# A change to a kernel

A Trainium2 kernel in raw Bass. Each change is traced through the code before it is run; then its result is given, and at the end why.

## The kernel

This version passes the check below. Parts that the changes do not touch are left out, as marked.

~~~python
import concourse.bass as bass
from concourse import mybir
from contextlib import ExitStack
def attention_channel_mix_block(nc, y, wq, bq, wk, bk, wv, bv, wo, bo, w_r, w_k, w_v, mu_r, mu_k, out):
    f32, f32r = mybir.dt.float32, mybir.dt.float32r
    ALU, ACT = mybir.AluOpType, mybir.ActivationFunctionType
    B, T, C = y.shape
    P = 128
    KC = C // P
    TG = 4
    GW = TG * P
    GB = T // GW
# ... lines 13 to 18 stand in the diff
    def width(G, c, p):
        return (p + 1) * P if c == G % GB else GW
    y_t = y.rearrange("b (n p) c -> p (b n) c", p=P)
    out_t = out.rearrange("b (n p) c -> p (b n) c", p=P)
    ctx = ExitStack()
    with ctx:
        def sb(name, shape, dt=f32):
            return ctx.enter_context(nc.sbuf_tensor(name, shape, dt))
        def sem(name):
            return ctx.enter_context(nc.semaphore(name))
        x_in = sb("x_in", [P, 2, TG, C])
        xhat = sb("xhat", [P, TG, C])
# ... lines 31 to 37 stand in the diff
        e_row = sb("e_row", [P, T])
        DIAG = [P * (p * (p + 1) // 2) for p in range(TG + 1)]
        e_diag = sb("e_diag", [P, DIAG[TG]])
        e_col = sb("e_col", [P, TG])
        prob = sb("prob", [P, 2, GW])
        pT_hi, pT_lo = sb("pT_hi", [P, 2, GW], f32r), sb("pT_lo", [P, 2, GW], f32r)
        hT = sb("hT", [P, 2, KC, GW + 1])
# ... lines 45 to 50 stand in the diff
        ffn_hi, ffn_lo = sb("ffn_hi", [P, 3, KC, C], f32r), sb("ffn_lo", [P, 3, KC, C], f32r)
        cols = sb("cols", [P, 8, KC])
        BQ, BK, BV, MU_R, MU_K, OM_R, OM_K = range(7)
        smalls = sb("smalls", [P, 8])
        bkq = sb("bkq", [P, KC])
        e_const = sb("e_const", [P, 1])
        b_out = sb("b_out", [P, C])
        ident = sb("ident", [P, P])
        minus_half = sb("minus_half", [P, TG])
        stats = sb("stats", [P, TG, 6])
        mean_var = sb("mean_var", [P, TG, 2])
        var_eps = sb("var_eps", [P, TG])
        rstd = sb("rstd", [P, TG])
        stats2 = sb("stats2", [P, TG, 6])
        mean_var2 = sb("mean_var2", [P, TG, 2])
        var_eps2 = sb("var_eps2", [P, TG])
        rstd2 = sb("rstd2", [P, TG])
        row_max = sb("row_max", [P, 2, TG])
        neg_max = sb("neg_max", [P, TG])
        alpha = sb("alpha", [P, TG])
        row_sum = sb("row_sum", [P, TG])
        part_sum = sb("part_sum", [P, TG])
        inv_sum = sb("inv_sum", [P, TG])
        raw_k, raw_q = h_out[:, 0:2, :], h_out[:, 2:4, :]
        raw_v, raw_o = x1[:, 0:2, :], x1[:, 2:4, :]
        raw_ffn = mix[:, 0:3, :].rearrange("p m (k c) -> p m k c", k=KC)
# ... lines 77 to 101 stand in the diff
        def store(sp, G):
            for i in range(2):
                sp.wait_ge(out_ready, 2 * G + i + 1)
                t = G * TG + 2 * i
                sp.dma_start(out_t[:, t:t + 2, :], h_out[:, 2 * i:2 * i + 2, :]).then_inc(stored, 16)
        @block.sync
        def _(sp):
            sp.dma_start(raw_k, halves(wk)).then_inc(w_loaded, 16)
            sp.dma_start(raw_q, halves(wq)).then_inc(w_loaded, 16)
            sp.dma_start(x_in[:, 0], y_t[:, 0:TG, :]).then_inc(x_loaded[0], 16)
# ... lines 112 to 123 left out
            store(sp, NG - 1)
            sp.wait_ge(stored, 32 * NG)
        @block.gpsimd
        def _(pool):
            g = nc.gpsimd
            g.memset(ident[:], 0.0).then_inc(const_ready, 1)
            g.memset(minus_half[:], -0.5).then_inc(const_ready, 1)
# ... lines 131 to 155 stand in the diff
                    w = (p + 1) * P
# ... lines 157 to 178 stand in the diff
            a = nc.scalar
            with nc.allow_non_contiguous_dma(reason="vectors of 256 numbers, once"):
                for i, vec in enumerate((bq, bk, bv, mu_r, mu_k)):
                    sc.dma_start(cols[:, i, :], vec.rearrange("(k p) -> p k", p=P)).then_inc(col_loaded, 16)
            for i, (dst, src) in enumerate(((wkT, bank_g[0]), (wqT, bank_g[1]), (wvT, bank_s[0]))):
                sc.wait_ge(fold_ready, i + 1)
                a.activation(dst, src[:].rearrange("p (k c) -> p k c", k=KC), ACT.Copy).then_inc(fold_moved, 1)
            def high(dst, src, done, **kw):
                a.activation(dst, src, ACT.Copy, **kw).then_inc(done, 1)
# ... lines 188 to 190 left out
            def kT_part(G, h):
                sc.wait_ge(kT_ready, KC * G + h + 1)
                if G == 0 and h == 0:
                    sc.wait_ge(fold_split, 3)
                g0 = (G % GB) * GW
                a.activation(kT_hi[:, h, g0:g0 + GW], bank_s[h][:], ACT.Identity, bias=bkq[:, h:h + 1]).then_inc(kT_high, 1)
            def v_part(G, t):
                sc.wait_ge(v_ready, TG * G + t + 1)
                high(v_hi[:, (G % GB) * TG + t, :], (bank_p + bank_o)[t][:, 0:C], v_high)
# ... lines 200 to 206 stand in the diff
            high(wkq_hi[:], bank_s[1][:].rearrange("p (k c) -> p k c", k=KC), fold_moved, scale=SCALE)
            sc.wait_ge(fold_ready, 5)
            for h in range(KC):
                high(wvo_hi[:, h, 0:C], (bank_o[0], bank_o[1])[h][:, 0:C], fold_moved)
            sc.wait_ge(fold_ready, 6)
            high(wvo_hi[:, :, C:C + 1], bank_p[0][:, 0:KC].rearrange("p (k a) -> p k a", a=1), fold_moved, scale=SCALE)
            for h in range(KC):
                kT_part(0, h)
# ... lines 215 to 251 stand in the diff
                def mu_part(j):
                    h, mu = j % KC, (MU_K, MU_R)[j // KC]
                    sc.wait_ge(hT_copied, KC * G + h + 1)
                    high(mix[:, j], hT[:, G % 2, h, 1:GW + 1], mu_done, scale=cols[:, mu, h:h + 1])
                def mix_part(j):
                    sc.wait_ge(mixed, 2 * KC * G + j + 1)
                    high(mix_hi[:, j], mix[:, j], mix_high)
# ... lines 259 to 311 stand in the diff
            def kT_part(G, h):
                dve.wait_ge(kT_high, KC * G + h + 1)
                g0 = (G % GB) * GW
                v.scalar_tensor_tensor(kT_lo[:, h, g0:g0 + GW], bank_s[h][:], bkq[:, h:h + 1],
                                       kT_hi[:, h, g0:g0 + GW].bitcast(f32), ALU.add, ALU.subtract).then_inc(kT_split, 1)
            def v_part(G, t):
                dve.wait_ge(v_high, TG * G + t + 1)
                bank, tile = (bank_p + bank_o)[t], (G % GB) * TG + t
                last = v.tensor_scalar(e_col[:, t:t + 1], bank[:, C:C + 1], e_const[:, 0:1], None, ALU.add)
# ... lines 321 to 331 stand in the diff
            for h in range(KC):
                xT_part(0, h)
            dve.wait_ge(fold_moved, 4)
            v.scalar_tensor_tensor(wkq_lo[:], bank_s[1][:].rearrange("p (k c) -> p k c", k=KC), SCALE,
                                   wkq_hi[:].bitcast(f32), ALU.mult, ALU.subtract).then_inc(fold_split, 1)
            dve.wait_ge(fold_moved, 6)
            for h in range(KC):
                last = v.tensor_tensor(wvo_lo[:, h, 0:C], bank_o[h][:, 0:C], wvo_hi[:, h, 0:C].bitcast(f32), ALU.subtract)
            dve.wait_ge(fold_moved, 7)
            v.scalar_tensor_tensor(wvo_lo[:, :, C:C + 1], bank_p[0][:, 0:KC].rearrange("p (k a) -> p k a", a=1), SCALE,
                                   wvo_hi[:, :, C:C + 1].bitcast(f32), ALU.mult, ALU.subtract).then_inc(fold_split, 1)
            v.tensor_scalar(e_const[:], bank_p[0][:, 2 * KC:2 * KC + 1], SCALE, None, ALU.mult)
            v.tensor_scalar(bkq[:], bank_p[0][:, KC:2 * KC], SCALE, None, ALU.mult).then_inc(fold_split, 1)
            dve.wait_ge(fold_ready, 7)
            v.tensor_tensor(b_out[:], bank_p[1][:, 0:C], bo_rows, ALU.add).then_inc(bias_ready, 1)
            for h in range(KC):
# ... lines 348 to 436 stand in the diff
                    v.scalar_tensor_tensor(mix[:, j], hT[:, G % 2, h, 0:GW], cols[:, om, h:h + 1], mix[:, j],
                                           ALU.mult, ALU.add).then_inc(mixed, 1)
# ... lines 439 to 455 stand in the diff
            mm = nc.tensor.matmul
            def product(dst, parts):
                last = None
                for n, (a_hi, a_lo, b_hi, b_lo) in enumerate(parts):
                    end = n == len(parts) - 1
                    mm(dst, a_hi, b_hi, start=n == 0, stop=False)
                    mm(dst, a_hi, b_lo, start=False, stop=False)
                    last = mm(dst, a_lo, b_hi, start=False, stop=end)
                return last
# ... lines 465 to 471 stand in the diff
                    for t in range(TG):
                        last = nc.tensor.transpose(bank_g[h][:, t * P:(t + 1) * P], xhat[:, t, h * P:(h + 1) * P], ident[:])
                    last.then_inc(xT_ready, 1)
            def kT(G):
                pe.wait_ge(xT_split, KC * (G + 1))
                for h in range(KC):
                    project(bank_s[h][:], wkq_hi, wkq_lo, slice(h * P, (h + 1) * P), xT_hi, xT_lo).then_inc(kT_ready, 1)
            def vv(G):
                if G > 0:
                    pe.wait_ge(o_added, FIRST[G])
                for t in range(TG):
                    rows = slice(t * P, (t + 1) * P)
                    product((bank_p + bank_o)[t][:, 0:C + 2],
                            [(xT_hi[:, k, rows], xT_lo[:, k, rows], wvo_hi[:, k, :], wvo_lo[:, k, :]) for k in range(KC)])\
# ... lines 486 to 530 stand in the diff
                for d in range(KC):
                    for k in range(KC):
                        last = nc.tensor.transpose(bank[:, d * C + k * P:d * C + (k + 1) * P], raw[:, k, d * P:(d + 1) * P], ident[:])
                last.then_inc(fold_ready, 1)
            pe.wait_ge(fold_moved, 3)
            xT(0)
            for h in range(KC):
                for d in range(KC):
                    last = mm(bank_s[1][:, h * C:(h + 1) * C], wkT[:, d, h * P:(h + 1) * P], wqT[:, d, :], start=d == 0, stop=d == KC - 1)
# ... lines 540 to 545 left out
            for dst, left, vec in ((0, wkT, BQ), (KC, wqT, BK)):
                for h in range(KC):
                    for d in range(KC):
                        last = mm(bank_p[0][:, dst + h:dst + h + 1], left[:, d, h * P:(h + 1) * P], cols[:, vec, d:d + 1],
                                  start=d == 0, stop=d == KC - 1)
            for d in range(KC):
                last = mm(bank_p[0][:, 2 * KC:2 * KC + 1], cols[:, BK, d:d + 1].to_broadcast([P, P]), cols[:, BQ, d:d + 1],
                          start=d == 0, stop=d == KC - 1)
            last.then_inc(fold_ready, 1)
            for d in range(KC):
                last = mm(bank_p[1][:, 0:C], cols[:, BV, d:d + 1].to_broadcast([P, P]), raw_o[:, d, :], start=d == 0, stop=d == KC - 1)
            last.then_inc(fold_ready, 1)
            pe.wait_ge(fold_split, 1)
            kT(0)
            pe.wait_ge(fold_split, 3)
# ... lines 561 to 570 stand in the diff
                                                   raw_ffn[:, i, d, k * P:(k + 1) * P], ident[:])
# ... lines 572 to 622 stand in the diff
_INS = ["L0_attn_y_all", "L0_attn_Wq", "L0_attn_bq", "L0_attn_Wk", "L0_attn_bk", "L0_attn_Wv", "L0_attn_bv", "L0_attn_Wo",
        "L0_attn_bo", "L0_ffn_W_r", "L0_ffn_W_k", "L0_ffn_W_v", "L0_ffn_mu_r", "L0_ffn_mu_k"]
def kernel(**inputs):
# ... lines 626 to 640 left out
~~~

## The check

Each version is built for the chip and then run in the instruction-level simulator with its race detector on. The run must end, and the outputs must be finite and agree with the reference within bounds. A version can fail by a data race, a semaphore race, a deadlock, NaN or inf, wrong values, a read of memory that it has not written, or a refusal by the build. The simulator fills memory that was never written with NaN and refuses most reads of bytes that still belong to an earlier tile.

## Change 1, to the kernel above

~~~diff
--- before.py
+++ after.py
@@ -13,6 +13,7 @@
     NG = B * GB
     SCALE = float(C) ** -0.5
     MASKED = -3.0e38
+    FFN_SCALE = (1.0, 1.0, 0.5)
     EPS = 1e-5
     STEPS = [[(c, p) for c in range(g + 1) for p in range(TG)] for g in (G % GB for G in range(NG))]
     FIRST = [sum(len(s) for s in STEPS[:G]) for G in range(NG + 1)]
@@ -31,7 +32,7 @@
         o_sum = sb("o_sum", [P, TG, C])
         x1 = sb("x1", [P, TG, C])
         h_out = sb("h_out", [P, TG, C])
-        sig = sb("sig", [P, TG, C])
+        gate = sb("gate", [P, TG, C])
         xT_hi, xT_lo = sb("xT_hi", [P, KC, GW], f32r), sb("xT_lo", [P, KC, GW], f32r)
         kT_hi, kT_lo = sb("kT_hi", [P, KC, T], f32r), sb("kT_lo", [P, KC, T], f32r)
         v_hi, v_lo = sb("v_hi", [P, T // P, C], f32r), sb("v_lo", [P, T // P, C], f32r)
@@ -45,6 +46,7 @@
         mix = sb("mix", [P, 2 * KC, GW])
         mix_hi, mix_lo = sb("mix_hi", [P, 2 * KC, GW], f32r), sb("mix_lo", [P, 2 * KC, GW], f32r)
         act = sb("act", [P, KC, GW])
+        relu = sb("relu", [P, GW])
         act_hi, act_lo = sb("act_hi", [P, KC, GW], f32r), sb("act_lo", [P, KC, GW], f32r)
         wkq_hi, wkq_lo = sb("wkq_hi", [P, KC, C], f32r), sb("wkq_lo", [P, KC, C], f32r)
         wvo_hi, wvo_lo = sb("wvo_hi", [P, KC, C + 2], f32r), sb("wvo_lo", [P, KC, C + 2], f32r)
@@ -77,25 +79,25 @@
         wkT = act[:, 0, :].rearrange("p (k c) -> p k c", k=KC)
         wqT = act[:, 1, :].rearrange("p (k c) -> p k c", k=KC)
         wvT = prob[:, 1, :].rearrange("p (k c) -> p k c", k=KC)
-        bo_rows = sig[:, 0, :]
+        bo_rows = gate[:, 0, :]
         bank_s, bank_p, bank_o, bank_g = [
             [ctx.enter_context(nc.psum_tensor(f"{n}{i}", [P, GW], f32)) for i in range(2)] for n in ("S", "PT", "O", "G")]
-        ffn_bank = (bank_g[1], bank_s[0], bank_s[1])
+        ffn_bank = (bank_g[0], bank_g[1], bank_g[0])
         x_loaded = [sem(f"x_loaded{i}") for i in range(2)]
         (w_loaded, col_loaded, ffn_loaded, stored, const_ready, fold_ready, fold_moved, fold_split,
          bias_ready, ffn_ready, ffn_high, ffn_split, om_ready, stat1, var1_ready, eps1_ready, rstd1_ready, xhat_ready, xb_ready,
          xT_ready, xT_high, xT_split, kT_ready, kT_high, kT_split, v_ready, v_high, v_split, ecol_ready,
          e_ready, e_copied, mask_ready, s_ready, s_used, nmax_ready, exp_done, alpha_done, pT_ready, pT_high,
          pT_split, sum_done, inv_ready, o_ready, o_added, x1_ready, stat2, var2_ready, eps2_ready, rstd2_ready,
-         h_ready, hT_ready, hT_copied, prev_ready, mu_done, mixed, mix_high, mix_split, k_ready, k_relu,
-         squared, act_high, act_split, r_ready, r_exp, sig_plus, sig_ready, ff_ready, ff_used, out_ready) = [sem(n) for n in (
+         h_ready, hT_ready, hT_copied, prev_ready, mu_done, mixed, mix_high, xk_split, xr_split, k_ready, k_relu,
+         squared, act_high, act_split, r_ready, gate_ready, ff_ready, ff_used, out_ready) = [sem(n) for n in (
             "w_loaded col_loaded ffn_loaded stored const_ready fold_ready fold_moved fold_split "
             "bias_ready ffn_ready ffn_high ffn_split om_ready stat1 var1_ready eps1_ready rstd1_ready xhat_ready xb_ready "
             "xT_ready xT_high xT_split kT_ready kT_high kT_split v_ready v_high v_split ecol_ready "
             "e_ready e_copied mask_ready s_ready s_used nmax_ready exp_done alpha_done pT_ready pT_high "
             "pT_split sum_done inv_ready o_ready o_added x1_ready stat2 var2_ready eps2_ready rstd2_ready "
-            "h_ready hT_ready hT_copied prev_ready mu_done mixed mix_high mix_split k_ready k_relu "
-            "squared act_high act_split r_ready r_exp sig_plus sig_ready ff_ready ff_used out_ready").split()]
+            "h_ready hT_ready hT_copied prev_ready mu_done mixed mix_high xk_split xr_split k_ready k_relu "
+            "squared act_high act_split r_ready gate_ready ff_ready ff_used out_ready").split()]
         block = ctx.enter_context(nc.Block())
         def halves(w):
             return w.rearrange("(k p) c -> p k c", p=P)
@@ -131,25 +133,29 @@
             pool.wait_ge(const_ready, 2)
             g.affine_select(out=ident[:], in_=ident[:], compare_op=ALU.not_equal, fill=1.0, base=0,
                             pattern=[[-1, P]], channel_multiplier=1).then_inc(const_ready, 1)
-            def rsqrt(mv, ve, rs, ready, eps_done, done, G):
-                pool.wait_ge(ready, G + 1)
-                g.tensor_scalar(ve[:], mv[:, :, 1], EPS, None, ALU.add).then_inc(eps_done, 1)
-                pool.wait_ge(eps_done, G + 1)
-                g.tensor_tensor(rs[:], ve[:], minus_half[:], ALU.pow).then_inc(done, 1)
+            def rsqrt(mv, ve, rs, ready, eps_done, done, count, tiles):
+                pool.wait_ge(ready, count)
+                g.tensor_scalar(ve[:, tiles], mv[:, tiles, 1], EPS, None, ALU.add).then_inc(eps_done, 1)
+                pool.wait_ge(eps_done, count)
+                g.tensor_tensor(rs[:, tiles], ve[:, tiles], minus_half[:, tiles], ALU.pow).then_inc(done, 1)
+            def rsqrt1(G):
+                rsqrt(mean_var, var_eps, rstd, var1_ready, eps1_ready, rstd1_ready, G + 1, slice(0, TG))
+            def rsqrt2(G, p):
+                rsqrt(mean_var2, var_eps2, rstd2, var2_ready, eps2_ready, rstd2_ready, TG * G + p + 1, slice(p, p + 1))
             def add_bias(G):
-                pool.wait_ge(xhat_ready, G + 1)
+                pool.wait_ge(xhat_ready, TG * (G + 1))
                 pool.wait_ge(bias_ready, 1)
                 for t in range(TG):
                     last = g.tensor_tensor(x_in[:, G % 2, t, :], x_in[:, G % 2, t, :], b_out[:], ALU.add)
                 last.then_inc(xb_ready, 1)
-            rsqrt(mean_var, var_eps, rstd, var1_ready, eps1_ready, rstd1_ready, 0)
+            rsqrt1(0)
             add_bias(0)
             def add_and_release(G):
                 for i in range(2):
                     pool.wait_ge(ff_used, 2 * G + i + 1)
                     s = slice(2 * i, 2 * i + 2)
                     g.tensor_tensor(h_out[:, s, :], h_out[:, s, :], x1[:, s, :], ALU.add).then_inc(out_ready, 1)
-            for G in range(NG):
+            def masks(G):
                 pool.wait_ge(e_copied, G + 1)
                 e0 = (G % GB) * GW
                 for p in range(TG):
@@ -157,22 +163,22 @@
                     g.affine_select(out=e_diag[:, DIAG[p]:DIAG[p] + w], in_=e_row[:, e0:e0 + w],
                                     compare_op=ALU.is_ge, fill=MASKED, base=p * P,
                                     pattern=[[-1, w]], channel_multiplier=1).then_inc(mask_ready, 1)
+            masks(0)
+            for G in range(NG):
                 if G > 0:
                     add_and_release(G - 1)
                 if G + 1 < NG:
-                    rsqrt(mean_var, var_eps, rstd, var1_ready, eps1_ready, rstd1_ready, G + 1)
+                    rsqrt1(G + 1)
                     add_bias(G + 1)
-                rsqrt(mean_var2, var_eps2, rstd2, var2_ready, eps2_ready, rstd2_ready, G)
-                for j in range(2 * KC):
+                for p in range(TG):
+                    rsqrt2(G, p)
+                if G + 1 < NG:
+                    masks(G + 1)
+                for h in range(KC):
+                    j = KC + h
                     pool.wait_ge(mix_high, 2 * KC * G + j + 1)
                     g.tensor_tensor(mix_lo[:, j], mix[:, j], mix_hi[:, j].bitcast(f32), ALU.subtract)\
-                        .then_inc(mix_split, 1)
-                for h in range(KC):
-                    pool.wait_ge(act_high, KC * G + h + 1)
-                    g.tensor_tensor(act[:, h], act[:, h], act[:, h], ALU.mult).then_inc(squared, 1)
-                    pool.wait_ge(squared, KC * G + h + 1)
-                    g.tensor_tensor(act_lo[:, h], act[:, h], act_hi[:, h].bitcast(f32), ALU.subtract)\
-                        .then_inc(act_split, 1)
+                        .then_inc(xr_split, 1)
             add_and_release(NG - 1)
         @block.scalar
         def _(sc):
@@ -200,7 +206,21 @@
             def e_part(G):
                 sc.wait_ge(e_ready, G + 1)
                 g0 = (G % GB) * GW
-                high(e_row[:, g0:g0 + GW], bank_g[0][:], e_copied)
+                high(e_row[:, g0:g0 + GW], bank_p[0][:], e_copied)
+            def exps(G, i):
+                c, p = STEPS[G][i]
+                w, s = width(G, c, p), FIRST[G] + i
+                sc.wait_ge(nmax_ready, s + 1)
+                acc = row_sum if c == 0 else part_sum
+                a.activation(prob[:, s % 2, 0:w], prob[:, s % 2, 0:w], ACT.Exp, bias=neg_max[:, p:p + 1],
+                             accum_out=acc[:, p:p + 1]).then_inc(exp_done, 1)
+                if c > 0:
+                    a.activation(alpha[:, p:p + 1], row_max[:, (c - 1) % 2, p:p + 1], ACT.Exp,
+                                 bias=neg_max[:, p:p + 1])
+            def pT_part(G, i):
+                w, s = width(G, *STEPS[G][i]), FIRST[G] + i
+                sc.wait_ge(pT_ready, s + 1)
+                high(pT_hi[:, s % 2, 0:w], bank_p[s % 2][:, 0:w], pT_high)
             for h in range(KC):
                 xT_part(0, h)
             sc.wait_ge(fold_ready, 4)
@@ -215,37 +235,27 @@
             for t in range(TG):
                 v_part(0, t)
             e_part(0)
+            exps(0, 0)
+            exps(0, 1)
             for i in range(3):
                 sc.wait_ge(ffn_ready, i + 1)
-                high(ffn_hi[:, i], ffn_bank[i][:].rearrange("p (k c) -> p k c", k=KC), ffn_high)
+                high(ffn_hi[:, i], ffn_bank[i][:].rearrange("p (k c) -> p k c", k=KC), ffn_high, scale=FFN_SCALE[i])
             for G in range(NG):
-                steps, base = STEPS[G], FIRST[G]
-                n = len(steps)
+                n = len(STEPS[G])
                 for i in range(n + 1):
-                    if i < n:
-                        c, p = steps[i]
-                        w = width(G, c, p)
-                        s = base + i
-                        sc.wait_ge(nmax_ready, s + 1)
-                        acc = row_sum if c == 0 else part_sum
-                        a.activation(prob[:, s % 2, 0:w], prob[:, s % 2, 0:w], ACT.Exp, bias=neg_max[:, p:p + 1],
-                                     accum_out=acc[:, p:p + 1]).then_inc(exp_done, 1)
-                        if c > 0:
-                            a.activation(alpha[:, p:p + 1], row_max[:, (c - 1) % 2, p:p + 1], ACT.Exp,
-                                         bias=neg_max[:, p:p + 1])
                     if i == n and G + 1 < NG:
                         xT_part(G + 1, 0)
                     if i >= 1:
-                        c, p = steps[i - 1]
-                        w = width(G, c, p)
-                        s = base + i - 1
-                        sc.wait_ge(pT_ready, s + 1)
-                        high(pT_hi[:, s % 2, 0:w], bank_p[s % 2][:, 0:w], pT_high)
+                        pT_part(G, i - 1)
                     if i == n and G + 1 < NG:
                         xT_part(G + 1, 1)
+                    if 2 <= i < n:
+                        exps(G, i)
                 if G + 1 < NG:
                     for h in range(KC):
                         kT_part(G + 1, h)
+                    for t in range(TG):
+                        v_part(G + 1, t)
                 for h in range(KC):
                     sc.wait_ge(hT_ready, KC * G + h + 1)
                     high(hT[:, G % 2, h, 1:GW + 1], bank_g[h][:], hT_copied)
@@ -259,53 +269,54 @@
                 mu_part(0)
                 mu_part(1)
                 if G + 1 < NG:
-                    v_part(G + 1, 0)
-                    v_part(G + 1, 1)
+                    e_part(G + 1)
                 mix_part(0)
                 mix_part(1)
-                if G + 1 < NG:
-                    v_part(G + 1, 2)
-                    v_part(G + 1, 3)
                 mu_part(2)
                 mu_part(3)
                 if G + 1 < NG:
-                    e_part(G + 1)
+                    exps(G + 1, 0)
                 mix_part(2)
+                if G + 1 < NG:
+                    exps(G + 1, 1)
                 mix_part(3)
                 for h in range(KC):
                     sc.wait_ge(k_ready, KC * G + h + 1)
-                    a.activation(act[:, h], bank_s[h][:], ACT.Relu).then_inc(k_relu, 1)
+                    a.activation(relu[:], bank_g[h][:], ACT.Relu).then_inc(k_relu, 1)
                     sc.wait_ge(k_relu, KC * G + h + 1)
-                    a.activation(act_hi[:, h], act[:, h], ACT.Square).then_inc(act_high, 1)
+                    a.activation(act[:, h], relu[:], ACT.Square).then_inc(squared, 1)
+                    sc.wait_ge(squared, KC * G + h + 1)
+                    high(act_hi[:, h], act[:, h], act_high)
                 for i in range(2):
                     sc.wait_ge(r_ready, 2 * G + i + 1)
-                    a.activation(sig[:, 2 * i:2 * i + 2, :], bank_g[i][:].rearrange("p (t c) -> p t c", c=C),
-                                 ACT.Exp, scale=-1.0).then_inc(r_exp, 1)
+                    a.activation(gate[:, 2 * i:2 * i + 2, :], bank_o[i][:].rearrange("p (t c) -> p t c", c=C),
+                                 ACT.Tanh, scale=0.5).then_inc(gate_ready, 1)
         @block.vector
         def _(dve):
             v = nc.vector
             def low(dst, src, hi, done):
                 v.tensor_tensor(dst, src, hi.bitcast(f32), ALU.subtract).then_inc(done, 1)
-            def norm_stats(src, st, mv, t):
-                v.bn_stats(st[:, t, :], src).then_inc(stat1 if st is stats else stat2, 1)
-            def aggregate(st, mv, stat, done, G):
-                dve.wait_ge(stat, TG * (G + 1))
+            def ln1_stats(G, t):
+                if t == 0:
+                    dve.wait_ge(x_loaded[G % 2], 16 * (G // 2 + 1))
+                v.bn_stats(stats[:, t, :], x_in[:, G % 2, t, :]).then_inc(stat1, 1)
+            def ln1_variance(G):
+                dve.wait_ge(stat1, TG * (G + 1))
                 for t in range(TG):
-                    last = v.bn_aggr(mv[:, t, :], st[:, t, :])
-                last.then_inc(done, 1)
-            def ln1(G, part):
-                if part == 0:
-                    dve.wait_ge(x_loaded[G % 2], 16 * (G // 2 + 1))
-                    for t in range(TG):
-                        v.bn_stats(stats[:, t, :], x_in[:, G % 2, t, :]).then_inc(stat1, 1)
-                if part == 1:
-                    aggregate(stats, mean_var, stat1, var1_ready, G)
-                if part == 2:
+                    last = v.bn_aggr(mean_var[:, t, :], stats[:, t, :])
+                last.then_inc(var1_ready, 1)
+            def ln1_apply(G, t):
+                if t == 0:
                     dve.wait_ge(rstd1_ready, G + 1)
-                    for t in range(TG):
-                        last = v.tensor_scalar(xhat[:, t, :], x_in[:, G % 2, t, :], mean_var[:, t, 0:1],
-                                               rstd[:, t:t + 1], ALU.subtract, ALU.mult)
-                    last.then_inc(xhat_ready, 1)
+                v.tensor_scalar(xhat[:, t, :], x_in[:, G % 2, t, :], mean_var[:, t, 0:1], rstd[:, t:t + 1],
+                                ALU.subtract, ALU.mult).then_inc(xhat_ready, 1)
+            def ln1_plan(n):
+                if n == TG:
+                    return {0: [(ln1_stats, 0), (ln1_stats, 1)], 1: [(ln1_stats, 2), (ln1_stats, 3), (ln1_variance,)],
+                            2: [(ln1_apply, 0), (ln1_apply, 1)], 3: [(ln1_apply, 2), (ln1_apply, 3)]}
+                plan = {t: [(ln1_stats, t)] for t in range(TG)}
+                plan[TG - 1] += [(ln1_variance,)]
+                return plan | {TG + t: [(ln1_apply, t)] for t in range(TG)}
             def xT_part(G, h):
                 dve.wait_ge(xT_high, KC * G + h + 1)
                 low(xT_lo[:, h], bank_g[h][:], xT_hi[:, h], xT_split)
@@ -321,11 +332,13 @@
                 if t == TG - 1:
                     last.then_inc(ecol_ready, 1)
                 low(v_lo[:, tile, :], bank[:, 0:C], v_hi[:, tile, :], v_split)
-            ln1(0, 0)
-            ln1(0, 1)
+            for t in range(TG):
+                ln1_stats(0, t)
+            ln1_variance(0)
             v.memset(wvo_hi[:, :, C:C + 2].bitcast(f32), 0.0).then_inc(om_ready, 1)
             v.memset(wvo_lo[:, :, C:C + 2].bitcast(f32), 0.0).then_inc(om_ready, 1)
-            ln1(0, 2)
+            for t in range(TG):
+                ln1_apply(0, t)
             dve.wait_ge(col_loaded, 80)
             v.tensor_scalar(cols[:, OM_R:OM_K + 1, :], cols[:, MU_R:MU_K + 1, :], -1.0, 1.0, ALU.mult, ALU.add)\
                 .then_inc(om_ready, 1)
@@ -348,89 +361,104 @@
                 kT_part(0, h)
             for t in range(TG):
                 v_part(0, t)
+            def scores(G, i):
+                c, p = STEPS[G][i]
+                w, s = width(G, c, p), FIRST[G] + i
+                if c == G % GB:
+                    dve.wait_ge(mask_ready, TG * G + p + 1)
+                    e_s = e_diag[:, DIAG[p]:DIAG[p] + w]
+                else:
+                    e_s = e_row[:, c * GW:c * GW + w]
+                dve.wait_ge(s_ready, s + 1)
+                before = MASKED if c == 0 else row_max[:, (c - 1) % 2, p:p + 1]
+                v.tensor_tensor_reduce(out=prob[:, s % 2, 0:w], in0=bank_s[s % 2][:, 0:w], in1=e_s, scale=1.0,
+                                       scalar=before, op0=ALU.add, op1=ALU.max,
+                                       accum_out=row_max[:, c % 2, p:p + 1]).then_inc(s_used, 1)
+                dve.wait_ge(s_used, s + 1)
+                v.tensor_scalar(neg_max[:, p:p + 1], row_max[:, c % 2, p:p + 1], -1.0, None, ALU.mult)\
+                    .then_inc(nmax_ready, 1)
+            def pT_part(G, i):
+                c, p = STEPS[G][i]
+                w, s = width(G, c, p), FIRST[G] + i
+                dve.wait_ge(pT_high, s + 1)
+                low(pT_lo[:, s % 2, 0:w], bank_p[s % 2][:, 0:w], pT_hi[:, s % 2, 0:w], pT_split)
+                if c > 0:
+                    v.scalar_tensor_tensor(row_sum[:, p:p + 1], row_sum[:, p:p + 1], alpha[:, p:p + 1],
+                                           part_sum[:, p:p + 1], ALU.mult, ALU.add).then_inc(sum_done, 1)
+            def o_part(G, i):
+                c, p = STEPS[G][i]
+                s = FIRST[G] + i
+                o = bank_o[s % 2][:, 0:C]
+                dve.wait_ge(o_ready, s + 1)
+                if c == 0:
+                    v.tensor_copy(o_sum[:, p, :], o).then_inc(o_added, 1)
+                else:
+                    v.scalar_tensor_tensor(o_sum[:, p, :], o_sum[:, p, :], alpha[:, p:p + 1], o,
+                                           ALU.mult, ALU.add).then_inc(o_added, 1)
+                if c == G % GB:
+                    v.reciprocal(inv_sum[:, p:p + 1], row_sum[:, p:p + 1]).then_inc(inv_ready, 1)
+                    dve.wait_ge(inv_ready, TG * G + p + 1)
+                    dve.wait_ge(o_added, s + 1)
+                    if p == 0:
+                        dve.wait_ge(xb_ready, G + 1)
+                        if G > 0:
+                            dve.wait_ge(out_ready, 2 * G)
+                    v.scalar_tensor_tensor(x1[:, p, :], o_sum[:, p, :], inv_sum[:, p:p + 1],
+                                           x_in[:, G % 2, p, :], ALU.mult, ALU.add).then_inc(x1_ready, 1)
+                    dve.wait_ge(x1_ready, TG * G + p + 1)
+                    v.bn_stats(stats2[:, p, :], x1[:, p, :]).then_inc(stat2, 1)
+                    dve.wait_ge(stat2, TG * G + p + 1)
+                    v.bn_aggr(mean_var2[:, p, :], stats2[:, p, :]).then_inc(var2_ready, 1)
+            def h_part(G, p):
+                dve.wait_ge(rstd2_ready, TG * G + p + 1)
+                if G > 0 and p == 0:
+                    dve.wait_ge(stored, 32 * G)
+                v.tensor_scalar(h_out[:, p, :], x1[:, p, :], mean_var2[:, p, 0:1], rstd2[:, p:p + 1],
+                                ALU.subtract, ALU.mult).then_inc(h_ready, 1)
+            def out_part(G):
+                dve.wait_ge(gate_ready, 2 * (G + 1))
+                for i in range(2):
+                    dve.wait_ge(ff_ready, 2 * G + i + 1)
+                    v.scalar_tensor_tensor(h_out[:, 2 * i:2 * i + 2, :].rearrange("p t c -> p (t c)"),
+                                           gate[:, 2 * i:2 * i + 2, :].rearrange("p t c -> p (t c)"), 1.0, bank_g[i][:],
+                                           ALU.add, ALU.mult).then_inc(ff_used, 1)
+            scores(0, 0)
+            scores(0, 1)
             for i in range(3):
                 dve.wait_ge(ffn_high, i + 1)
-                low(ffn_lo[:, i], ffn_bank[i][:].rearrange("p (k c) -> p k c", k=KC), ffn_hi[:, i], ffn_split)
-            def out_part(G):
-                for i in range(2):
-                    dve.wait_ge(ff_ready, 2 * G + i + 1)
-                    dve.wait_ge(sig_ready, 2 * G + i + 1)
-                    v.tensor_tensor(h_out[:, 2 * i:2 * i + 2, :], bank_g[i][:].rearrange("p (t c) -> p t c", c=C),
-                                    sig[:, 2 * i:2 * i + 2, :], ALU.mult).then_inc(ff_used, 1)
+                v.scalar_tensor_tensor(ffn_lo[:, i], ffn_bank[i][:].rearrange("p (k c) -> p k c", k=KC), FFN_SCALE[i],
+                                       ffn_hi[:, i].bitcast(f32), ALU.mult, ALU.subtract).then_inc(ffn_split, 1)
             for G in range(NG):
-                steps, base = STEPS[G], FIRST[G]
-                n = len(steps)
-                g = G % GB
+                n, g = len(STEPS[G]), G % GB
+                plan = ln1_plan(n) if G + 1 < NG else {}
                 for i in range(n + 2):
-                    if i < n:
-                        c, p = steps[i]
-                        w, s = width(G, c, p), base + i
-                        if c == g:
-                            dve.wait_ge(mask_ready, TG * G + p + 1)
-                            e_s = e_diag[:, DIAG[p]:DIAG[p] + w]
-                        else:
-                            e_s = e_row[:, c * GW:c * GW + w]
-                        dve.wait_ge(s_ready, s + 1)
-                        before = MASKED if c == 0 else row_max[:, (c - 1) % 2, p:p + 1]
-                        v.tensor_tensor_reduce(out=prob[:, s % 2, 0:w], in0=bank_s[s % 2][:, 0:w], in1=e_s, scale=1.0,
-                                               scalar=before, op0=ALU.add, op1=ALU.max,
-                                               accum_out=row_max[:, c % 2, p:p + 1]).then_inc(s_used, 1)
-                        dve.wait_ge(s_used, s + 1)
-                        v.tensor_scalar(neg_max[:, p:p + 1], row_max[:, c % 2, p:p + 1], -1.0, None, ALU.mult)\
-                            .then_inc(nmax_ready, 1)
-                    if i == 0 and G > 0:
-                        out_part(G - 1)
+                    if 2 <= i < n:
+                        scores(G, i)
                     if i == n and G + 1 < NG:
                         xT_part(G + 1, 0)
                     if 1 <= i <= n:
-                        c, p = steps[i - 1]
-                        w, s = width(G, c, p), base + i - 1
-                        dve.wait_ge(pT_high, s + 1)
-                        low(pT_lo[:, s % 2, 0:w], bank_p[s % 2][:, 0:w], pT_hi[:, s % 2, 0:w], pT_split)
-                        if c > 0:
-                            v.scalar_tensor_tensor(row_sum[:, p:p + 1], row_sum[:, p:p + 1], alpha[:, p:p + 1],
-                                                   part_sum[:, p:p + 1], ALU.mult, ALU.add).then_inc(sum_done, 1)
+                        pT_part(G, i - 1)
+                    for what, *args_ in plan.get(i, ()):
+                        what(G + 1, *args_)
+                    if i == 1 and G > 0:
+                        out_part(G - 1)
                     if i == n and G + 1 < NG:
                         xT_part(G + 1, 1)
                     if i >= 2:
-                        c, p = steps[i - 2]
-                        s = base + i - 2
-                        o = bank_o[s % 2][:, 0:C]
-                        dve.wait_ge(o_ready, s + 1)
-                        if c == 0:
-                            v.tensor_copy(o_sum[:, p, :], o).then_inc(o_added, 1)
-                        else:
-                            v.scalar_tensor_tensor(o_sum[:, p, :], o_sum[:, p, :], alpha[:, p:p + 1], o,
-                                                   ALU.mult, ALU.add).then_inc(o_added, 1)
-                        if c == g:
-                            v.reciprocal(inv_sum[:, p:p + 1], row_sum[:, p:p + 1]).then_inc(inv_ready, 1)
-                            dve.wait_ge(inv_ready, TG * G + p + 1)
-                            dve.wait_ge(o_added, s + 1)
-                            if p == 0:
-                                dve.wait_ge(xb_ready, G + 1)
-                                if G > 0:
-                                    dve.wait_ge(out_ready, 2 * G)
-                            v.scalar_tensor_tensor(x1[:, p, :], o_sum[:, p, :], inv_sum[:, p:p + 1],
-                                                   x_in[:, G % 2, p, :], ALU.mult, ALU.add).then_inc(x1_ready, 1)
-                            dve.wait_ge(x1_ready, TG * G + p + 1)
-                            v.bn_stats(stats2[:, p, :], x1[:, p, :]).then_inc(stat2, 1)
-                    if G + 1 < NG and 1 <= i <= 3:
-                        ln1(G + 1, i - 1)
-                aggregate(stats2, mean_var2, stat2, var2_ready, G)
+                        o_part(G, i - 2)
+                    if i >= n - 1:
+                        h_part(G, i - (n - 1))
                 if g == 0:
                     v.memset(hT[:, G % 2, :, 0:1], 0.0).then_inc(prev_ready, 1)
                 else:
                     v.tensor_copy(hT[:, G % 2, :, 0:1], hT[:, (G - 1) % 2, :, GW:GW + 1]).then_inc(prev_ready, 1)
-                dve.wait_ge(rstd2_ready, G + 1)
-                if G > 0:
-                    dve.wait_ge(stored, 32 * G)
-                for t in range(TG):
-                    last = v.tensor_scalar(h_out[:, t, :], x1[:, t, :], mean_var2[:, t, 0:1], rstd2[:, t:t + 1],
-                                           ALU.subtract, ALU.mult)
-                last.then_inc(h_ready, 1)
-                if G + 1 < NG:
-                    for h in range(KC):
-                        kT_part(G + 1, h)
+                if G + 1 < NG:
+                    kT_part(G + 1, 0)
+                h_part(G, TG - 1)
+                if G + 1 < NG:
+                    kT_part(G + 1, 1)
+                    for t in range(TG):
+                        v_part(G + 1, t)
                 def mix_part(j):
                     h, om = j % KC, (OM_K, OM_R)[j // KC]
                     dve.wait_ge(mu_done, 2 * KC * G + j + 1)
@@ -439,17 +467,18 @@
                 dve.wait_ge(prev_ready, G + 1)
                 mix_part(0)
                 mix_part(1)
-                if G + 1 < NG:
-                    for t in range(TG):
-                        v_part(G + 1, t)
+                for h in range(KC):
+                    dve.wait_ge(mix_high, 2 * KC * G + h + 1)
+                    low(mix_lo[:, h], mix[:, h], mix_hi[:, h], xk_split)
+                if G + 1 < NG:
+                    scores(G + 1, 0)
                 mix_part(2)
+                if G + 1 < NG:
+                    scores(G + 1, 1)
                 mix_part(3)
-                for i in range(2):
-                    dve.wait_ge(r_exp, 2 * G + i + 1)
-                    s = sig[:, 2 * i:2 * i + 2, :]
-                    v.tensor_scalar(s, s, 1.0, None, ALU.add).then_inc(sig_plus, 1)
-                    dve.wait_ge(sig_plus, 2 * G + i + 1)
-                    v.reciprocal(s, s).then_inc(sig_ready, 1)
+                for h in range(KC):
+                    dve.wait_ge(act_high, KC * G + h + 1)
+                    low(act_lo[:, h], act[:, h], act_hi[:, h], act_split)
             out_part(NG - 1)
         @block.tensor
         def _(pe):
@@ -465,7 +494,7 @@
             def project(dst, w_hi, w_lo, cols_, x_hi, x_lo):
                 return product(dst, [(w_hi[:, k, cols_], w_lo[:, k, cols_], x_hi[:, k, :], x_lo[:, k, :]) for k in range(KC)])
             def xT(G):
-                pe.wait_ge(xhat_ready, G + 1)
+                pe.wait_ge(xhat_ready, TG * (G + 1))
                 if G >= 2:
                     pe.wait_ge(ff_used, 2 * (G - 1))
                 for h in range(KC):
@@ -486,45 +515,67 @@
                         .then_inc(v_ready, 1)
             def e(G):
                 pe.wait_ge(ecol_ready, G + 1)
-                if G > 0:
-                    pe.wait_ge(hT_copied, KC * G)
+                pe.wait_ge(v_split, TG * (G + 1))
                 for t in range(TG):
-                    last = nc.tensor.transpose(bank_g[0][:, t * P:(t + 1) * P], e_col[:, t:t + 1].to_broadcast([P, P]), ident[:])
+                    last = nc.tensor.transpose(bank_p[0][:, t * P:(t + 1) * P], e_col[:, t:t + 1].to_broadcast([P, P]), ident[:])
                 last.then_inc(e_ready, 1)
             def hTr(G):
-                pe.wait_ge(h_ready, G + 1)
+                pe.wait_ge(h_ready, TG * (G + 1))
                 for h in range(KC):
                     for t in range(TG):
                         last = nc.tensor.transpose(bank_g[h][:, t * P:(t + 1) * P], h_out[:, t, h * P:(h + 1) * P], ident[:])
                     last.then_inc(hT_ready, 1)
             def kk(G):
-                pe.wait_ge(mix_split, 2 * KC * G + KC)
-                if G + 1 < NG:
-                    pe.wait_ge(kT_split, KC * (G + 2))
-                for h in range(KC):
-                    project(bank_s[h][:], ffn_hi[:, 0], ffn_lo[:, 0], slice(h * P, (h + 1) * P),
+                pe.wait_ge(xk_split, KC * (G + 1))
+                for h in range(KC):
+                    project(bank_g[h][:], ffn_hi[:, 0], ffn_lo[:, 0], slice(h * P, (h + 1) * P),
                             mix_hi[:, 0:KC], mix_lo[:, 0:KC]).then_inc(k_ready, 1)
-            def rr(G):
-                pe.wait_ge(mix_split, 2 * KC * (G + 1))
-                if G + 1 < NG:
-                    pe.wait_ge(e_copied, G + 2)
+            def by_rows(banks, x_hi, x_lo, w_hi, w_lo, done):
                 for i in range(2):
                     for t in range(2 * i, 2 * i + 2):
                         rows = slice(t * P, (t + 1) * P)
-                        last = product(bank_g[i][:, (t % 2) * C:(t % 2 + 1) * C],
-                                       [(mix_hi[:, KC + k, rows], mix_lo[:, KC + k, rows], ffn_hi[:, 1, k, :], ffn_lo[:, 1, k, :])
-                                        for k in range(KC)])
-                    last.then_inc(r_ready, 1)
+                        last = product(banks[i][:, (t % 2) * C:(t % 2 + 1) * C],
+                                       [(x_hi[:, k, rows], x_lo[:, k, rows], w_hi[:, k, :], w_lo[:, k, :]) for k in range(KC)])
+                    last.then_inc(done, 1)
+            def rr(G):
+                pe.wait_ge(xr_split, KC * (G + 1))
+                if G + 1 == NG:
+                    pe.wait_ge(o_added, FIRST[NG])
+                by_rows(bank_o, mix_hi[:, KC:], mix_lo[:, KC:], ffn_hi[:, 1], ffn_lo[:, 1], r_ready)
             def ff(G):
                 pe.wait_ge(act_split, KC * (G + 1))
-                pe.wait_ge(r_exp, 2 * (G + 1))
-                for i in range(2):
-                    for t in range(2 * i, 2 * i + 2):
-                        rows = slice(t * P, (t + 1) * P)
-                        last = product(bank_g[i][:, (t % 2) * C:(t % 2 + 1) * C],
-                                       [(act_hi[:, k, rows], act_lo[:, k, rows], ffn_hi[:, 2, k, :], ffn_lo[:, 2, k, :])
-                                        for k in range(KC)])
-                    last.then_inc(ff_ready, 1)
+                by_rows(bank_g, act_hi, act_lo, ffn_hi[:, 2], ffn_lo[:, 2], ff_ready)
+            def scores(G, i):
+                c, p = STEPS[G][i]
+                s, rows = FIRST[G] + i, slice(p * P, (p + 1) * P)
+                keys = slice(c * GW, c * GW + max(width(G, c, p), 2 * P))
+                if i >= 2:
+                    pe.wait_ge(s_used, s - 1)
+                else:
+                    pe.wait_ge(kT_split, KC * (G + 1))
+                product(bank_s[s % 2][:, 0:keys.stop - keys.start],
+                        [(xT_hi[:, k, rows], xT_lo[:, k, rows], kT_hi[:, k, keys], kT_lo[:, k, keys]) for k in range(KC)])\
+                    .then_inc(s_ready, 1)
+            def pT(G, i):
+                s = FIRST[G] + i
+                pe.wait_ge(exp_done, s + 1)
+                if i == 0:
+                    pe.wait_ge(e_copied, G + 1)
+                for b in range(width(G, *STEPS[G][i]) // P):
+                    last = nc.tensor.transpose(bank_p[s % 2][:, b * P:(b + 1) * P], prob[:, s % 2, b * P:(b + 1) * P], ident[:])
+                last.then_inc(pT_ready, 1)
+            def pv(G, i):
+                c, p = STEPS[G][i]
+                s = FIRST[G] + i
+                pe.wait_ge(pT_split, s + 1)
+                if i >= 2:
+                    pe.wait_ge(o_added, s - 1)
+                elif G > 0:
+                    pe.wait_ge(gate_ready, 2 * G)
+                product(bank_o[s % 2][:, 0:C],
+                        [(pT_hi[:, s % 2, b * P:(b + 1) * P], pT_lo[:, s % 2, b * P:(b + 1) * P],
+                          v_hi[:, c * TG + b, :], v_lo[:, c * TG + b, :]) for b in range(width(G, c, p) // P)])\
+                    .then_inc(o_ready, 1)
             pe.wait_ge(const_ready, 3)
             for i, (raw, bank, need) in enumerate(((raw_k, bank_g[0], 32), (raw_q, bank_g[1], 32), (raw_v, bank_s[0], 80))):
                 pe.wait_ge(w_loaded, need if i else 80)
@@ -561,10 +612,12 @@
             pe.wait_ge(bias_ready, 1)
             vv(0)
             e(0)
+            scores(0, 0)
+            scores(0, 1)
             pe.wait_ge(ffn_loaded, 48)
             for i in range(3):
-                if i == 1:
-                    pe.wait_ge(kT_split, KC)
+                if i == 2:
+                    pe.wait_ge(ffn_split, 1)
                 for k in range(KC):
                     for d in range(KC):
                         last = nc.tensor.transpose(ffn_bank[i][:, k * C + d * P:k * C + (d + 1) * P],
@@ -572,51 +625,26 @@
                 last.then_inc(ffn_ready, 1)
             pe.wait_ge(ffn_split, 3)
             for G in range(NG):
-                steps, base = STEPS[G], FIRST[G]
-                n, g = len(steps), G % GB
-                pe.wait_ge(kT_split, KC * (G + 1))
-                if G > 0:
-                    pe.wait_ge(k_relu, KC * G)
+                n = len(STEPS[G])
                 for i in range(n + 2):
-                    if i < n:
-                        c, p = steps[i]
-                        s, rows = base + i, slice(p * P, (p + 1) * P)
-                        w = max(width(G, c, p), 2 * P)
-                        keys = slice(c * GW, c * GW + w)
-                        if i >= 2:
-                            pe.wait_ge(s_used, s - 1)
-                        product(bank_s[s % 2][:, 0:w],
-                                [(xT_hi[:, k, rows], xT_lo[:, k, rows], kT_hi[:, k, keys], kT_lo[:, k, keys]) for k in range(KC)])\
-                            .then_inc(s_ready, 1)
-                    if i == 0 and G > 0:
-                        ff(G - 1)
+                    if 2 <= i < n:
+                        scores(G, i)
                     if i == n and G + 1 < NG:
                         xT(G + 1)
                     if 1 <= i <= n:
-                        c, p = steps[i - 1]
-                        s = base + i - 1
-                        pe.wait_ge(exp_done, s + 1)
-                        if i == 1:
-                            pe.wait_ge(v_split, TG * (G + 1))
-                        for b in range(width(G, c, p) // P):
-                            last = nc.tensor.transpose(bank_p[s % 2][:, b * P:(b + 1) * P], prob[:, s % 2, b * P:(b + 1) * P], ident[:])
-                        last.then_inc(pT_ready, 1)
+                        pT(G, i - 1)
+                    if i == 1 and G > 0:
+                        ff(G - 1)
                     if i >= 2:
-                        c, p = steps[i - 2]
-                        s = base + i - 2
-                        pe.wait_ge(pT_split, s + 1)
-                        if i >= 4:
-                            pe.wait_ge(o_added, s - 1)
-                        product(bank_o[s % 2][:, 0:C],
-                                [(pT_hi[:, s % 2, b * P:(b + 1) * P], pT_lo[:, s % 2, b * P:(b + 1) * P],
-                                  v_hi[:, c * TG + b, :], v_lo[:, c * TG + b, :]) for b in range(width(G, c, p) // P)])\
-                            .then_inc(o_ready, 1)
+                        pv(G, i - 2)
                 if G + 1 < NG:
                     kT(G + 1)
+                    vv(G + 1)
                 hTr(G)
                 if G + 1 < NG:
-                    vv(G + 1)
                     e(G + 1)
+                    scores(G + 1, 0)
+                    scores(G + 1, 1)
                 kk(G)
                 rr(G)
             ff(NG - 1)
~~~

### Trace

1. Hunks in order.
- Constants: `FFN_SCALE = (1.0, 1.0, 0.5)`.
- Buffers: `sig` becomes `gate`; new `relu` [P, GW], 2 KiB per partition.
- `ffn_bank` becomes G0, G1, G0. Semaphores `mix_split`, `r_exp`, `sig_plus`, `sig_ready` go; `xk_split`, `xr_split`, `gate_ready` come.
- Pool: `rsqrt2` per tile, `masks(G+1)` a group early, only the two `xr_split` subtractions kept.
- Scalar: e read from `bank_p[0]`, `exps(G+1,0..1)` early, Relu/Square/Copy into relu/act/act_hi, Tanh gate.
- Vector: LN1 spread over a plan, LN2 per tile, `scores` early, `out_part` at trip 1, `xk_split`, `act_split`.
- Tensor: e in `bank_p[0]`, kk in `bank_g`, rr in `bank_o`, ff in `bank_g`, early scores.

2. Names. The semaphore tuple and string both run `mix_high xk_split xr_split k_ready ... r_ready gate_ready ff_ready ff_used out_ready`, so they unpack alike. Every printed use of a removed name is gone. `xhat_ready` now counts TG per group; its printed waits are `TG * (G + 1)` in `add_bias` and `xT`. Each reworked semaphore has a single incrementing engine.

3. FFN setup banks. G0 and G1 last held xT(0), whose readers end in `xT_split`; `kT(0)` waits for 2. Trip i=2 reuses G0 after `ffn_split` 1, and that subtraction itself follows `ffn_high` 1. Both readers are finished. `scores(0,0)` and `(0,1)` sit in S0 and S1 after `kT_split` 2. Clean.

4. Bank P0 for e. `vv` writes P0, P1, O0, O1; `e` waits `v_split` TG*(G+1), which follows the Scalar copies too. The next writer is pT step 0. FIRST is a multiple of 4, so s%2 = 0 and it hits P0; it waits `e_copied` G+1. Step 1 uses P1, covered by `v_split`. Step 2 uses P0 again after `pv(0)` waited `pT_split` for step 0? At trip 2 PE runs pT(1) and then pv(0), and at trip 3 pT(2). Closed.

5. Bank G cycle. xT(G+1) at trip n waits `ff_used` 2G when G+1>=2; for xT(1) the FFN use ended at `ffn_split` 3. hTr(G) follows kT(G+1), which waits `xT_split`; in the last group it waits `h_ready` 4*NG, behind `out_part(NG-2)` on Vector. kk(G) overwrites G0/G1 after `xk_split` 2(G+1): this requires `mix_high`, `mixed`, `mu_done`, and before them `hT_copied` for both h. ff(G) overwrites after `act_split`, which follows the Relu reads. All ordered.

6. Bank O cycle. vv(G+1) waits `o_added` FIRST[G+1]. rr(G) follows e(G+1), hence `v_split`; the last group has its own `pe.wait_ge(o_added, FIRST[NG])`. The next pv, steps 0 and 1, waits `gate_ready` 2G, meaning both Tanh reads. Later steps wait `o_added` s-1. Ordered.

7. Bank S. kT(G+1) follows `xT_split`, behind all Vector score reads in its queue; the Trainium skill states VectorE's queue is strict FIFO. Early scores wait `kT_split` 2(G+2), behind both kT readers. Steps 2 onward wait `s_used` s-1. kk no longer touches S, so dropping the `k_relu` wait is harmless.

8. prob, neg_max, alpha. At trip i Vector writes prob[s%2] after pT_part(i-2) in trip i-1 waited `pT_high`, so transpose i-2 has read it. The two early scores follow pT_part(n-1). alpha[p] is rewritten by step i+4, whose `nmax_ready` follows o_part(i) at trip i+2. row_sum[0..1] for the next group is written after Vector's `scores(G+1,0..1)`, behind the reciprocals.

9. LN1 plan deadlock? n=4: stats at trips 0 and 1, variance at trip 1, then `out_part(G-1)`, apply at trips 2 and 3. Pool does add_and_release(G-1), rsqrt1(G+1), add_bias(G+1), rsqrt2(G,0). Trip 3 issues apply 2,3 before `h_part(G,0)`, so `xhat_ready` 4(G+2) arrives before that wait. n=8: apply at trips 4..7, h_part(0) at trip 7 after it. Larger n ends apply earlier relative to n-1. x1 at p=0 waits `out_ready` 2G at trip n-2 >= 2, after out_part at trip 1.

10. x_in loads and stores: the first stats(G+1) now stand before `out_part(G-1)`. If the sync queue places store(G-1) ahead of load G+1, this would stall. Those sync lines are left out, so this remains open; nothing printed shows that order.

11. LN2 per tile. o_part(p) at trip n-2+p raises `var2_ready` 4G+p+1; h_part(p) is a trip later, and h_part(3) after the loop. `rstd2` slices [P,1] match on all operands. h_out is guarded by `stored` 32G. mean_var2 reuse stays behind h_part through `h_ready`, `hT_ready`, `hT_copied` and Vector's `mu_done` wait.

12. Group tail, cross-engine. PE: kT, vv, hTr, e, scores, kk, rr. Scalar: kT, v, hT, mu0-1, e, mix0-1, mu2-3, exp0, mix2, exp1, mix3. Vector: kT0, h3, kT1, v, mix0-1, two lows, score0, mix2, score1, mix3, act lows. Scalar exp0 needs score0, which needs `mix_high` 1-2, already issued, and, where its step reads `e_diag`, masks. Pool reaches masks after rsqrt2(G,3), then needs `e_copied`, issued before mix0 on Scalar. mix2 on Scalar needs Vector mix2, after score0 only. exp1 follows score1; mix3 last. Pool's `xr_split` comes after, then rr. No cycle.

13. Masks buffer. e_diag for G+1 is overwritten after `e_copied` G+2, which depends on `v_split` of G+1, behind all scores(G). e_row of a new batch has the same chain. At the first group masks(0) follows add_bias(0), which needs only earlier work.

14. Single-buffer relu: Relu h, wait `k_relu`, Square, wait `squared` h+1, Copy; Relu h+1 follows that wait. act of the next group is written after kk, behind ff, which waited `act_split`. act_hi is likewise behind ff's reads.

15. mix and gate reuse. mu_part(G+1) waits `hT_copied`, behind hTr(G+1), behind kk(G) and rr(G), which waited both splits. gate is rewritten after rr(G+1), behind hTr(G+1), behind `h_ready`, behind `out_part(G)`. bo_rows in gate is read before `bias_ready`, ahead of any Tanh.

16. Arithmetic. sigmoid(x) = 0.5(1+tanh(x/2)). ff uses `ffn_hi[:, 2]`, the 0.5-scaled matrix; ffn_lo subtracts hi from 0.5*src. out_part computes (gate+1)*bank, with one PSUM input, as VectorE allows. Act = relu squared, low = act - act_hi. Exact in form. The Trainium skill lists tanh in `exp_and_others`.

17. Space: `relu` adds 2 KiB; T is not printed, so no total can be formed.

18. Forecast: no fault in the printed lines. The riskiest access is rr into `bank_o`, closed by `gate_ready` 2G in pv and `v_split` in e. The residual risk is the unseen sync order of step 10.

Verdict before the run: it passes the check (chance of passing: 83 in 100).

### Result

The version passed the check.

## Why change 1 passed

A near version failed with a data race:

~~~text
RaceCondition: Single-core race (core 0)
READ(gate) without proper synchronization with prior op WRITE(gate) which is Activation instruction #438, but this READ is only synchronized with Activation instructions through #437.
Prior Instruction I-1315 : ACT Activation wait:S[r_ready]>=15 out=[dt.float32@gate_set:[[1024, 128], [1, 512]]] in=[dt.float32@O0_set:[[512, 128], [1, 512]], 0, 0.5, 0] func=ActivationFunctionType.Tanh  update:S[gate_ready]++1
[cut]
~~~

From that version to this one:

~~~diff
--- before.py
+++ after.py
@@ -417,4 +417,5 @@
                                 ALU.subtract, ALU.mult).then_inc(h_ready, 1)
             def out_part(G):
+                dve.wait_ge(gate_ready, 2 * (G + 1))
                 for i in range(2):
                     dve.wait_ge(ff_ready, 2 * G + i + 1)
~~~

The easiest place to break is `gate`, written by ScalarE's `ACT.Tanh` and read by VectorE in `out_part`. The old `ff` waited for `r_exp`, and `out_part` for `sig_ready`; this change drops both. The new `ff(G)` waits only for `act_split`, so `ff_ready` says nothing about the Tanh, which Scalar issues after both `act_hi` copies. The line that closes it is `dve.wait_ge(gate_ready, 2 * (G + 1))`.

The near version lacks exactly that line. Its message names the Tanh with `wait:S[r_ready]>=15`. By `sc.wait_ge(r_ready, 2 * G + i + 1)` that is G = 7, i = 0. The read was covered only through Activation #437, one short of the Tanh at #438; #437 is likely the last `act_hi` copy, reached through `act_high`.

Group 7 is likely the last, served by `out_part(NG - 1)`. Earlier groups call `out_part(G - 1)` after `pT_part(G, 0)`, whose `pT_high` wait names a Scalar instruction issued after both Tanhs; that likely covered them. After the last group no such wait stands.

The rule, from the message: a read of what an engine wrote must be synchronized with that engine's instructions up to and including the prior write, here Activation #438. With the line, 2(G+1) counts both Tanhs of every group, all on Scalar. The simulator pass settles nothing about a chip.

The trace in hindsight. The forecast was right. The reasons have a gap, though: no step asks what orders the read of `gate` in `out_part` after the Tanh. Step 15 closes only the rewrite ("behind `out_part(G)`"), and step 16 checks only the arithmetic of that read. Step 18 ranks rr into `bank_o` as riskiest, while the near run points at `gate`. Steps 4 to 9 and 12 carried the rest of the pass, and their counts stand on recount. Step 10 rested on left-out sync lines; the result settles that this order does not stall in the simulator. Step 17 formed no space total; the build accepted the kernel.

To carry over. When a change drops a producer's semaphore wait from an intermediate engine, check that each consumer is still ordered after that producer, directly or through other waits, and test the last loop trip, where later waits that covered the read by accident are missing.
